# Attention layer: four one-hot buffers in place of two, a re-peeled group loop, and SBUF scopes regrouped by lifetime

A Trainium2 kernel in raw Bass, reviewed for correctness before it was run.

## The reference

~~~python
import numpy as np
import jax
import jax.numpy as jnp
def _softmax(x, axis=-1):
    return jax.nn.softmax(x, axis=axis)
def _gelu(x):
    return jax.nn.gelu(x, approximate=True)
def _silu(x):
    return jax.nn.silu(x)
def _sigmoid(x):
    return jax.nn.sigmoid(x)
def _layernorm(x, axis=-1, eps=1e-05):
    m = jnp.mean(x, axis=axis, keepdims=True)
    v = jnp.var(x, axis=axis, keepdims=True)
    return (x - m) / jnp.sqrt(v + eps)
def _scatter_add(tgt, idx, src, axis=0):
    return tgt.at[idx].add(src)
def _segment_sum(src, seg, n):
    return jax.ops.segment_sum(src, seg, n)
kernel_name = 'mk_gnn_preln_d2_gnn_r8_703ef8'
def setup_inputs(seed: int=0):
    np.random.seed(seed)
    _w = jnp.asarray
    def _rec_inputs():
        import jax
        import jax.numpy as jnp
        _gk = jax.random.key(seed)
        x = -0.000124 + 1 * jax.random.normal(jax.random.fold_in(_gk, 1), (6250, 256), jnp.float32)
        _s = jax.random.randint(jax.random.fold_in(_gk, 2), (50000,), 0, 6250, jnp.int32)
        _d = jax.random.randint(jax.random.fold_in(_gk, 3), (50000,), 0, 6250, jnp.int32)
        _loop = jnp.arange(6250, dtype=jnp.int32)
        src = jnp.concatenate([_s, _d, _loop])
        dst = jnp.concatenate([_d, _s, _loop])
        _o = jnp.argsort(dst, stable=True)
        src = src[_o]
        dst = dst[_o]
        edge_weight = jax.random.uniform(jax.random.fold_in(_gk, 12), (106250,), jnp.float32, 0.0, 0.999999)
        return (x, src, dst, edge_weight)
    x, src, dst, edge_weight = _rec_inputs()
    def _L0_gnn_setup():
        import jax, jax.numpy as jnp
        import numpy as np
        N_NODES = 18870
        N_EDGES = 150000
        DIM = 256
        EPS = 1e-05
        def _layer_norm(x, g, b):
            mu = jnp.mean(x, axis=-1, keepdims=True)
            var = jnp.mean(jnp.square(x - mu), axis=-1, keepdims=True)
            return (x - mu) * jax.lax.rsqrt(var + EPS) * g + b
        def _gcn_conv(x, edge_index, edge_weight, W, b):
            n = x.shape[0]
            row, col = (edge_index[0], edge_index[1])
            loop = jnp.arange(n, dtype=row.dtype)
            row = jnp.concatenate([row, loop])
            col = jnp.concatenate([col, loop])
            ew = jnp.concatenate([edge_weight, jnp.ones((n,), dtype=x.dtype)])
            deg = jax.ops.segment_sum(ew, col, num_segments=n)
            dis = jnp.where(deg > 0, jax.lax.rsqrt(jnp.where(deg > 0, deg, 1.0)), 0.0)
            norm = dis[row] * ew * dis[col]
            h = x @ W.T
            msg = h[row] * norm[:, None]
            out = jax.ops.segment_sum(msg, col, num_segments=n)
            return out + b
        def _block(x, edge_index, edge_weight, g, bln, W, b):
            h = _layer_norm(x, g, bln)
            h = _gcn_conv(h, edge_index, edge_weight, W, b)
            h = jax.nn.relu(h)
            return x + h
        key = jax.random.key(seed)
        ks = jax.random.split(key, 8)
        s = 0.05
        return {'x': jax.random.normal(ks[0], (N_NODES, DIM), dtype=jnp.float32), 'edge_index': jax.random.randint(ks[1], (2, N_EDGES), 0, N_NODES, dtype=jnp.int64) if jax.config.jax_enable_x64 else jax.random.randint(ks[1], (2, N_EDGES), 0, N_NODES).astype(jnp.int32), 'edge_weight': jax.random.uniform(ks[2], (N_EDGES,), dtype=jnp.float32), 'ln6_g': jnp.ones((DIM,), jnp.float32), 'ln6_b': jnp.zeros((DIM,), jnp.float32), 'W6': jax.random.normal(ks[3], (DIM, DIM), jnp.float32) * s, 'b6': jnp.zeros((DIM,), jnp.float32), 'ln7_g': jnp.ones((DIM,), jnp.float32), 'ln7_b': jnp.zeros((DIM,), jnp.float32), 'W7': jax.random.normal(ks[4], (DIM, DIM), jnp.float32) * s, 'b7': jnp.zeros((DIM,), jnp.float32), 'Wp': jax.random.normal(ks[5], (DIM, DIM), jnp.float32) * s, 'bp': jnp.zeros((DIM,), jnp.float32)}
    _L0_gnn_all = _L0_gnn_setup()
    _L0_gnn_in = {k: v for k, v in _L0_gnn_all.items() if k in ('ln6_g', 'ln6_b', 'W6', 'b6', 'ln7_g', 'ln7_b', 'W7', 'b7', 'Wp', 'bp')}
    del _L0_gnn_all
    def _L1_gnn_setup():
        import jax, jax.numpy as jnp
        import numpy as np
        N = 1250
        E = 40000
        IN = 256
        H = 4
        C1 = 64
        C2 = 256
        def _segment_softmax(logits, seg, n):
            m = jax.lax.stop_gradient(jax.ops.segment_max(logits, seg, num_segments=n))
            e = jnp.exp(logits - m[seg])
            s = jax.ops.segment_sum(e, seg, num_segments=n)
            return e / (s[seg] + 1e-16)
        def _prelu(x, a):
            return jnp.where(x > 0, x, a * x)
        key = jax.random.key(seed)
        ks = jax.random.split(key, 12)
        g = lambda k, shp: jax.random.normal(k, shp, jnp.float32) * 0.05
        return {'x': jax.random.normal(ks[0], (N, IN), jnp.float32), 'edge_index': jax.random.randint(ks[1], (2, E), 0, N), 'gat_W': g(ks[2], (IN, H * C1)), 'att_src': g(ks[3], (H, C1)), 'att_dst': g(ks[4], (H, C1)), 'gat_bias': jnp.zeros((H * C1,), jnp.float32), 'prelu1_a': jnp.full((H * C1,), 0.25, jnp.float32), 'Wq': g(ks[5], (H * C1, C2)), 'bq': jnp.zeros((C2,), jnp.float32), 'Wk': g(ks[6], (H * C1, C2)), 'bk': jnp.zeros((C2,), jnp.float32), 'Wv': g(ks[7], (H * C1, C2)), 'bv': jnp.zeros((C2,), jnp.float32), 'Wskip': g(ks[8], (H * C1, C2)), 'bskip': jnp.zeros((C2,), jnp.float32), 'prelu2_a': jnp.full((C2,), 0.25, jnp.float32)}
    _L1_gnn_all = _L1_gnn_setup()
    _L1_gnn_in = {k: v for k, v in _L1_gnn_all.items() if k in ('gat_W', 'att_src', 'att_dst', 'gat_bias', 'prelu1_a', 'Wq', 'bq', 'Wk', 'bk', 'Wv', 'bv', 'Wskip', 'bskip', 'prelu2_a')}
    del _L1_gnn_all
    return {'x': x, 'src': src, 'dst': dst, 'edge_weight': edge_weight, 'L0_gnn_ln6_g': _L0_gnn_in['ln6_g'], 'L0_gnn_ln6_b': _L0_gnn_in['ln6_b'], 'L0_gnn_W6': _L0_gnn_in['W6'], 'L0_gnn_b6': _L0_gnn_in['b6'], 'L0_gnn_ln7_g': _L0_gnn_in['ln7_g'], 'L0_gnn_ln7_b': _L0_gnn_in['ln7_b'], 'L0_gnn_W7': _L0_gnn_in['W7'], 'L0_gnn_b7': _L0_gnn_in['b7'], 'L0_gnn_Wp': _L0_gnn_in['Wp'], 'L0_gnn_bp': _L0_gnn_in['bp'], 'L1_gnn_gat_W': _L1_gnn_in['gat_W'], 'L1_gnn_att_src': _L1_gnn_in['att_src'], 'L1_gnn_att_dst': _L1_gnn_in['att_dst'], 'L1_gnn_gat_bias': _L1_gnn_in['gat_bias'], 'L1_gnn_prelu1_a': _L1_gnn_in['prelu1_a'], 'L1_gnn_Wq': _L1_gnn_in['Wq'], 'L1_gnn_bq': _L1_gnn_in['bq'], 'L1_gnn_Wk': _L1_gnn_in['Wk'], 'L1_gnn_bk': _L1_gnn_in['bk'], 'L1_gnn_Wv': _L1_gnn_in['Wv'], 'L1_gnn_bv': _L1_gnn_in['bv'], 'L1_gnn_Wskip': _L1_gnn_in['Wskip'], 'L1_gnn_bskip': _L1_gnn_in['bskip'], 'L1_gnn_prelu2_a': _L1_gnn_in['prelu2_a']}
def reference(x, src, dst, edge_weight, L0_gnn_ln6_g, L0_gnn_ln6_b, L0_gnn_W6, L0_gnn_b6, L0_gnn_ln7_g, L0_gnn_ln7_b, L0_gnn_W7, L0_gnn_b7, L0_gnn_Wp, L0_gnn_bp, L1_gnn_gat_W, L1_gnn_att_src, L1_gnn_att_dst, L1_gnn_gat_bias, L1_gnn_prelu1_a, L1_gnn_Wq, L1_gnn_bq, L1_gnn_Wk, L1_gnn_bk, L1_gnn_Wv, L1_gnn_bv, L1_gnn_Wskip, L1_gnn_bskip, L1_gnn_prelu2_a):
    import jax
    import jax.numpy as jnp
    def _L0_gnn_ref(x, edge_index, edge_weight, ln6_g, ln6_b, W6, b6, ln7_g, ln7_b, W7, b7, Wp, bp):
        import jax, jax.numpy as jnp
        import numpy as np
        N_NODES = 18870
        N_EDGES = 150000
        DIM = 256
        EPS = 1e-05
        def _layer_norm(x, g, b):
            mu = jnp.mean(x, axis=-1, keepdims=True)
            var = jnp.mean(jnp.square(x - mu), axis=-1, keepdims=True)
            return (x - mu) * jax.lax.rsqrt(var + EPS) * g + b
        def _gcn_conv(x, edge_index, edge_weight, W, b):
            n = x.shape[0]
            row, col = (edge_index[0], edge_index[1])
            loop = jnp.arange(n, dtype=row.dtype)
            row = jnp.concatenate([row, loop])
            col = jnp.concatenate([col, loop])
            ew = jnp.concatenate([edge_weight, jnp.ones((n,), dtype=x.dtype)])
            deg = jax.ops.segment_sum(ew, col, num_segments=n)
            dis = jnp.where(deg > 0, jax.lax.rsqrt(jnp.where(deg > 0, deg, 1.0)), 0.0)
            norm = dis[row] * ew * dis[col]
            h = x @ W.T
            msg = h[row] * norm[:, None]
            out = jax.ops.segment_sum(msg, col, num_segments=n)
            return out + b
        def _block(x, edge_index, edge_weight, g, bln, W, b):
            h = _layer_norm(x, g, bln)
            h = _gcn_conv(h, edge_index, edge_weight, W, b)
            h = jax.nn.relu(h)
            return x + h
        x = _block(x, edge_index, edge_weight, ln6_g, ln6_b, W6, b6)
        x = _block(x, edge_index, edge_weight, ln7_g, ln7_b, W7, b7)
        return x @ Wp.T + bp
    def _L1_gnn_ref(x, edge_index, gat_W, att_src, att_dst, gat_bias, prelu1_a, Wq, bq, Wk, bk, Wv, bv, Wskip, bskip, prelu2_a):
        import jax, jax.numpy as jnp
        import numpy as np
        N = 1250
        E = 40000
        IN = 256
        H = 4
        C1 = 64
        C2 = 256
        def _segment_softmax(logits, seg, n):
            m = jax.lax.stop_gradient(jax.ops.segment_max(logits, seg, num_segments=n))
            e = jnp.exp(logits - m[seg])
            s = jax.ops.segment_sum(e, seg, num_segments=n)
            return e / (s[seg] + 1e-16)
        def _prelu(x, a):
            return jnp.where(x > 0, x, a * x)
        n = x.shape[0]
        loops = jnp.arange(n)
        src = jnp.concatenate([edge_index[0], loops])
        dst = jnp.concatenate([edge_index[1], loops])
        h = (x @ gat_W).reshape(n, H, C1)
        a_src = jnp.einsum('nhc,hc->nh', h, att_src)
        a_dst = jnp.einsum('nhc,hc->nh', h, att_dst)
        logits = jax.nn.leaky_relu(a_src[src] + a_dst[dst], negative_slope=0.2)
        alpha = _segment_softmax(logits, dst, n)
        msg = h[src] * alpha[:, :, None]
        x1 = jax.ops.segment_sum(msg, dst, num_segments=n).reshape(n, H * C1) + gat_bias
        x1 = _prelu(x1, prelu1_a)
        q = x1 @ Wq + bq
        k = x1 @ Wk + bk
        v = x1 @ Wv + bv
        s2, d2 = (edge_index[0], edge_index[1])
        scale = 1.0 / jnp.sqrt(jnp.float32(C2))
        logits2 = jnp.einsum('ec,ec->e', q[d2], k[s2]) * scale
        alpha2 = _segment_softmax(logits2, d2, n)
        out = jax.ops.segment_sum(v[s2] * alpha2[:, None], d2, num_segments=n)
        out = out + x1 @ Wskip + bskip
        return _prelu(out, prelu2_a)
    edge_index = jnp.stack([src, dst])
    h = jnp.maximum(_layernorm(x, axis=-1), 0.0)
    x = x + _L0_gnn_ref(h, edge_index, edge_weight, L0_gnn_ln6_g, L0_gnn_ln6_b, L0_gnn_W6, L0_gnn_b6, L0_gnn_ln7_g, L0_gnn_ln7_b, L0_gnn_W7, L0_gnn_b7, L0_gnn_Wp, L0_gnn_bp)
    h = jnp.maximum(_layernorm(x, axis=-1), 0.0)
    x = x + _L1_gnn_ref(h, edge_index, L1_gnn_gat_W, L1_gnn_att_src, L1_gnn_att_dst, L1_gnn_gat_bias, L1_gnn_prelu1_a, L1_gnn_Wq, L1_gnn_bq, L1_gnn_Wk, L1_gnn_bk, L1_gnn_Wv, L1_gnn_bv, L1_gnn_Wskip, L1_gnn_bskip, L1_gnn_prelu2_a)
    return x
_drawn_inputs = setup_inputs
def setup_inputs(seed=0):
    import zlib
    import numpy as np
    out = dict(_drawn_inputs(seed))
    spreads = {'L0_gnn_ln6_g': (1.0, 0.6),
     'L0_gnn_ln6_b': (0.0, 0.1),
     'L0_gnn_b6': (0.0, 0.1),
     'L0_gnn_ln7_g': (1.0, 0.6),
     'L0_gnn_ln7_b': (0.0, 0.1),
     'L0_gnn_b7': (0.0, 0.1),
     'L0_gnn_bp': (0.0, 0.1),
     'L1_gnn_gat_bias': (0.0, 0.1),
     'L1_gnn_prelu1_a': (0.25, 0.6),
     'L1_gnn_bq': (0.0, 2.0),
     'L1_gnn_bk': (0.0, 2.0),
     'L1_gnn_bv': (0.0, 0.1),
     'L1_gnn_bskip': (0.0, 0.1),
     'L1_gnn_prelu2_a': (0.25, 0.6)}
    factors = {'L1_gnn_att_src': 8.0, 'L1_gnn_att_dst': 29.269, 'L1_gnn_Wq': 21.854, 'L1_gnn_Wk': 8.0}
    for name, (base, spread) in spreads.items():
        noise = np.random.default_rng([zlib.crc32(name.encode()), seed]).standard_normal(out[name].shape)
        drawn = base * np.exp(spread * noise) if base else spread * noise
        out[name] = jnp.asarray(drawn.astype(out[name].dtype))
    for name, factor in factors.items():
        out[name] = (out[name] * factor).astype(out[name].dtype)
    return out
~~~

## The kernel before

This version passed the check below.

Parts that the change does not touch are left out, as marked.

~~~python
from contextlib import ExitStack
import concourse.bass as bass
from concourse import mybir
F32 = mybir.dt.float32
I32 = mybir.dt.int32
I16 = mybir.dt.int16
ALU = mybir.AluOpType
ACT = mybir.ActivationFunctionType
P = 128
N = 6250
E = 106250
D = 256
H = 4
HC = D // H
U = 8
GE = U * P
NG = -(-E // GE)
NC = NG * U
NT = -(-N // P)
NP = NT * P
NW = NP + P
ROW = 260
RW = D + 1
AGW = 264
UW = 16
GW = UW * P
NGW = NC // UW
NBW = 4
QW = 4
NLOOP = 8
LN_EPS = 1e-5
BIG = 1.0e30
IOA = bass.IndirectOffsetOnAxis
TW = 6
NCH = -(-NC // P)
TABLE_BITS = (1 << 14) - 1
TABLE_FITS = "the table is worked out from the group's own destinations"
WINDOW_FITS = "a group's windows end less than P nodes after the next group's first node"
class Shared:
    pass
class Tally:
    def __init__(self, eng, sem):
        self.eng, self.sem, self.base, self.k = eng, sem, 0, 0
    def at(self, base):
        self.base, self.k = base, 0
    def chain(self, ins):
        self.k += 1
        ins.then_inc(self.sem, 1)
        self.eng.wait_ge(self.sem, self.base + self.k)
        return ins
def load_pack(nc, m, eng, g):
    both = eng.value_load(m.ctw[0:1, bass.ds(g * TW + TW - 1, 1)]) & TABLE_BITS
    bounded = lambda v, lo, hi: nc.s_assert_within(v, lo, hi, skip_runtime_bounds_check_because=TABLE_FITS)
    return bounded(both & 63, 1, NT), bounded(both >> 6, 0, NT)
def semaphores(nc, c, tag):
# ... lines 56 to 59 left out
    def sem(name):
        sems.append(nc.alloc_semaphore(tag + name))
        return sems[-1]
    c.callback(release)
    return sem
def hold(m, eng):
    eng.sem_inc(m.held[str(eng.engine)], 1)
def window_start(nc, d0, i):
    return nc.s_assert_within(d0 + i * P, 0, NP - 1, skip_runtime_bounds_check_because=WINDOW_FITS)
def load_wide(nc, m, eng, g, keys):
    lim = {"d0": (0, 0, N - 1), "nwin": (1, 1, NT), "base": (2, 0, NGW + NT), "last": (3, 0, N - 1), "xb": (4, 0, NT)}
    return [nc.s_assert_within(eng.value_load(m.ctw[0:1, bass.ds(g * TW + k, 1)]) & TABLE_BITS, lo, hi,
                               skip_runtime_bounds_check_because=TABLE_FITS)
            for k, lo, hi in (lim[n] for n in keys)]
def first_layer(nc, m, a):
    TB = 4
    NTB = NGW // TB
    A = 8
    B = P // A
    LB = 7
    NLB = NT // LB
    GC = 8
    NGC = -(-NGW // GC)
    CW = D + 2
    LD, ST, KN = 32, 32, 10
    NH = NBW * UW
    assert NTB * TB == NGW and NLB * LB == NT
    with ExitStack() as c:
        tag = "g1_"
        sb = lambda n, s, d=F32: c.enter_context(nc.sbuf_tensor(tag + n, s, d))
        sem = semaphores(nc, c, tag)
        psb = lambda n: c.enter_context(nc.psum_tensor(tag + n, [P, 512], F32))
        G = sb("G", [P, NBW, UW, CW])
        with ExitStack() as ids_only:
            dstR = ids_only.enter_context(nc.sbuf_tensor(tag + "dstR", [P, NC], I32))
# ... lines 95 to 116 left out
        with ExitStack() as rows_only:
            h = rows_only.enter_context(nc.sbuf_tensor(tag + "h", [P, NT, RW], F32))
# ... lines 119 to 123 left out
        psW = c.enter_context(nc.psum_tensor(tag + "psW", [P, 2, 512], F32))
# ... lines 125 to 142 left out
        WLOADS = ((m.w6, "W6T"), (m.w7, "W7T"), (m.wp, "WpT"), (m.wv, "Wv"), (m.wsk, "Wskip"))
        NWL = len(WLOADS) + len(m.ROWS) + 1
# ... lines 145 to 172 left out
                    pool.indirect_dma_start(G[:, b, u, 0:width], None, m.t1,
                                            IOA(ap=m.srcI[:, g * UW + u:g * UW + u + 1], axis=0)).then_inc(s_g[b][u // QW], 16)
        @block.sync
        def _(sp):
            for j in range(1, NLB, 2):
                sp.dma_start(h[:, batch(j), 0:D], rows(a["x"])[:, batch(j), :]).then_inc(s_x[j], 16)
            sp.dma_start(m.srcI[:], a["src_cols"]).then_inc(s_si, 16)
            with nc.allow_non_contiguous_dma(reason="first destination of each group"):
                sp.dma_start(d0w[0:1, 0:NGW], a["ends"][0:1, :, 0]).then_inc(s_ld, 16)
            sp.dma_start(m.wF[:, 0:NC], a["w_cols"]).then_inc(s_ld, 16)
            sp.dma_start(dstR[:], a["dst_cols"]).then_inc(s_ld, 16)
            sp.wait_ge(s_set, 2)
            sp.dma_start(m.t1[NP:NW, :], zrow[:, 0, 0:RW]).then_inc(s_z1, 16)
            for j in range(NLB):
                sp.wait_ge(s_nrm2, j + 1)
                sp.dma_start(rows(m.t1)[:, batch(j), :], h[:, batch(j), :]).then_inc(s_t1[j], 16)
            sp.wait_ge(s_sr16, 1)
            sp.dma_start(m.srow.rearrange("(q e) -> q e", e=P), sr16[:]).then_inc(s_srow, 16)
            for k, n in enumerate(m.ROWS):
                sp.dma_start(m.rows[:, k, :], a[n].partition_broadcast(P)).then_inc(s_w, 16)
            for t_, n in WLOADS:
                sp.dma_start(t_[:], a[n].rearrange("(k p) n -> p k n", p=P)).then_inc(s_w, 16)
            sp.dma_start(m.bsk[:], a["bskip"].rearrange("(a n) -> a n", a=1)).then_inc(s_w, 16)
            def sources(b):
                sp.dma_start(srow[:, b % 2, :], m.srow[b * UW * P:(b + 1) * UW * P].partition_broadcast(P)).then_inc(s_sl[b], 16)
            sp.wait_ge(s_srow, 16)
            sources(0)
            sources(1)
            sp.wait_ge(s_set, 2)
            for t_, n in ((m.t3, AGW), (m.xa, D), (m.sk, D), (m.t2, D), (m.x1, RW), (m.t4, RW), (m.qk, RW)):
                sp.dma_start(t_[NP - P:NW, :].rearrange("(k p) n -> p k n", p=P), zrow[:, :, 0:n]).then_inc(s_z, 16)
            sp.dma_start(m.h0[NP:NW, :], zrow[:, 0, 0:D]).then_inc(s_z, 16)
            sp.wait_ge(s_z, 16 * 8)
            sp.wait_ge(s_sums, 2)
            with nc.allow_non_contiguous_dma(reason="the blocks of a group's own rows and columns"):
                for gi in range(TB):
                    sp.dma_start(m.wsum.rearrange("(t g a b) -> g a t b", g=TB, a=A, b=B)[gi],
                                 sums[gi * A:gi * A + A, :, gi, :]).then_inc(s_wst, 16)
# ... lines 211 to 217 left out
            places = m.relrow.rearrange("(c w e) -> w c e", w=P, e=P)
            sp.dma_start(places[:, 0:NC // P, :], rr[:, 0:NC // P, :]).then_inc(s_z, 16)
            sp.dma_start(places[0:NC % P, NC // P, :], rr[0:NC % P, NC // P, :]).then_inc(s_z, 16)
            sp.wait_ge(s_dis, 1)
            with nc.allow_non_contiguous_dma(reason="a column of the table"):
                sp.dma_start(rows(m.t1)[:, :, D], dis[:]).then_inc(s_col, 16)
            for b in range(2, NBW):
                sp.wait_ge(s_lh, b - 1)
                sources(b)
            sp.wait_ge(s_col, 16)
            sp.wait_ge(s_w, 16 * NWL)
            def load(n, start):
                sp.dma_start(own[:], m.t1[bass.ds(start, P), :]).then_inc(s_own, 16)
# ... lines 231 to 260 left out
        def _(dve):
# ... lines 262 to 315 left out
            for t in range(NTB):
# ... lines 317 to 323 left out
                dve.wait_ge(s_v, y.base + y.k)
                nc.vector.tensor_tensor(four(hi[:, t % 2], A), four(hi[:, t % 2], A), each(m.wF[:, 0:NC], A), ALU.mult).then_inc(s_hi, 1)
            y.chain(nc.vector.memset(zero[:], 0.0))
            y.chain(nc.vector.tensor_tensor(spw[0:1, 0:NGW], d0w[0:1, 1:NGW + 1], d0w[0:1, 0:NGW], ALU.subtract))
# ... lines 328 to 387 left out
            for k in range(NGC):
# ... lines 389 to 398 left out
                if k == 0:
                    dve.wait_ge(s_pt, 1)
                nc.vector.tensor_tensor(hi3, hi3, each(psT[:, 0:NGW], NT), ALU.mult).then_inc(s_hi2, 1)
            dve.wait_ge(s_mm2, NGC)
            y.chain(nc.vector.tensor_scalar(deg[:], psO[:, 0:NT], 1.0, None, ALU.add))
# ... lines 404 to 660 left out
def second_layer(nc, m, a_in):
# ... lines 662 to 664 left out
    LD, ST, KN = 48, 32, 5
    with ExitStack() as c:
        sb = lambda n, s, d=F32: c.enter_context(nc.sbuf_tensor(tag + n, s, d))
        sem = semaphores(nc, c, tag)
        psb = lambda n: c.enter_context(nc.psum_tensor(tag + n, [P, 512], F32))
        G = sb("G", [P, NBW, UW, D])
# ... lines 671 to 692 left out
        WLOADS = ((gw, "gat_W"), (gwT, "gat_WT"), (att, "att"), (wqT, "WqT"), (wkb, "WkTb"))
# ... lines 694 to 838 left out
        def _(pe):
            def products():
                pe.wait_ge(s_d0, 1)
                nc.tensor.matmul(psG[:, 0:NGW], m.ones[0:1, :], d0f[:], start=True, stop=True).then_inc(s_rel, 1)
                pe.wait_ge(s_w, 16 * (len(WLOADS) + 1))
                for k in range(2):
                    for j in range(2):
# ... lines 846 to 861 left out
            def multiply(n, r, out, rhs, width, ready, done):
                pe.wait_ge(ready, n + 1)
                hold(m, pe)
                nc.tensor.matmul(out[:, 0:width], lt[:, r, 0:P], rhs[:, 0, 0:width], start=True, stop=False)
                nc.tensor.matmul(out[:, 0:width], lt[:, r, P:2 * P], rhs[:, 1, 0:width], start=False, stop=True).then_inc(done, 1)
            def step(n, j):
                if j == 0:
# ... lines 869 to 911 left out
        def _(act):
# ... lines 913 to 923 left out
            def result(n):
# ... lines 925 to 927 left out
                hold(m, act)
                nc.scalar.activation(t3[:], psG[:, 0:AGW], ACT.Copy, scale=rd[:, 0:1]).then_inc(s_res, 1)
            act.wait_ge(s_zero, 1)
            act.sem_inc(s_ev, 1)
            with act.Fori(0, NGW) as k:
                nwin, past = load_pack(nc, m, act, k)
                base = past + k
                with act.Fori(0, nwin) as i:
                    w = base + i
                    node(w)
                    act.wait_ge(s_ohu, (w + 2) * UW)
                    hold(m, act)
                    nc.scalar.activation(stage[:], ps[:, 0:D], ACT.Copy).then_inc(s_ev, 1)
                    result(w)
                act.sem_inc(s_done, 1)
            base, = load_wide(nc, m, act, NGW, ("base",))
            node(base)
            result(base)
def gat_layer(nc, m):
    tag = "g3_"
    LD, ST, NQ = 16, 48, UW // QW
    GL = UW * 16
    SW = HC + 1
    with ExitStack() as c:
        sb = lambda n, s, d=F32: c.enter_context(nc.sbuf_tensor(tag + n, s, d))
        sem = semaphores(nc, c, tag)
        psb = lambda n, s: c.enter_context(nc.psum_tensor(tag + n, s, F32))
        G, Gp = sb("G", [P, NBW, UW, AGW]), sb("Gp", [P, 2, UW, AGW])
        oh, ohT = sb("oh", [P, 2, UW, P]), sb("ohT", [P, UW, P])
        relx, relz, scol, stage = sb("relx", [P, UW]), sb("relz", [P, UW]), sb("scol", [P, H]), sb("stage", [P, AGW])
        win, winx, mkr = sb("win", [P, 2, H]), sb("winx", [P, H]), sb("mkr", [H, 2, 3 * (P + 1)])
        relb = sb("relb", [P, 2, UW * P], I16)
        L, F, W, M, W2 = (sb(n, [P, H, UW]) for n in ("L", "F", "W", "M", "W2"))
        T, z, mkx = sb("T", [P, 2, H, UW]), sb("z", [P, H, UW + 1]), sb("mkx", [P, 2, H, UW])
        run, In, Lb, Out = sb("run", [H, P + 1]), sb("In", [H, P]), sb("Lb", [H, P + 1]), sb("Out", [H, P])
        pf, rec, e = sb("pf", [1, H]), sb("rec", [P, AGW]), sb("e", [P, 2, H])
        v, v2, t4, lt, q_ = sb("v", [P, D]), sb("v2", [P, D]), sb("t4r", [P, RW]), sb("lt", [P, 2, P]), sb("q", [P, RW])
        skip = sb("skip", [P, D])
        mx, ls, m2, ab, sm, rs = (sb(n, [P, H]) for n in ("mx", "ls", "m2", "ab", "sm", "rs"))
        psA, psP, ps, psN, psO, psR = (psb("psA", [P, 512]), psb("psP", [P, 512]), psb("ps", [P, 512]), psb("psN", [P, 512]),
                                       psb("psO", [P, 512]), psb("psR", [P, 512]))
        psW, psK = psb("psW", [P, 512]), psb("psK", [P, 512])
        psB = psR[:, 256:256 + 2 * H].rearrange("p (j h) -> p j h", j=2)
        psF = psN[:, 272:272 + H]
        p = psP[:, 0:H * UW].rearrange("p (h u) -> p h u", h=H)
        s_g = [sem(f"gath{b}") for b in range(NBW)]
        s_mk = [sem(f"mk{b}") for b in range(2)]
        s_win = [sem(f"win{b}") for b in range(2)]
        s_rb = [sem(f"rb{b}") for b in range(2)]
        (s_zero, s_relx, s_oh, s_hT, s_pa, s_aq, s_pw, s_agx, s_ev, s_scol, s_pf, s_mkx, s_L, s_F, s_s1, s_rt, s_run, s_Lb, s_In,
         s_s2, s_cpy, s_bt, s_edge, s_W2, s_M, s_z, s_exp, s_lastM, s_gp, s_xch, s_xoh, s_xpa, s_xpu, s_xwin, s_own,
         s_node, s_ex, s_exn, s_e, s_used, s_red, s_x1, s_turn, s_lt, s_prod, s_res, s_st) = (sem(n) for n in (
             "zero", "relx", "oh", "hT", "pa", "aq", "pw", "agx", "ev", "scol", "pf", "mkx", "L", "F", "s1", "rt", "run", "Lb", "In",
             "s2", "cpy", "bt", "edge", "W2", "M", "z", "exp", "lastM", "gp", "xch", "xoh", "xpa", "xpu", "xwin", "own",
             "node", "ex", "exn", "e", "used", "red", "x1", "turn", "lt", "prod", "res", "st"))
        block = c.enter_context(nc.Block())
        heads = lambda t_: t_.rearrange("p u (h c) -> p u h c", h=H)
        uh = lambda t_: t_.rearrange("p h u -> p u h")
        flat = lambda t_: t_.rearrange("p h u -> p (h u)")
        cols = lambda t_, k: t_[:, bass.ds(k * UW, UW)]
        KN = 9
        def passes(eng, body):
            body(0, 0, 0, 0, None)
            with nc.Fori(0, (NGW - 1) // NLOOP, engines=bass.OrderedEngineSet([eng.engine]), hint_back_edge=True) as t:
                past = None
                for j in range(1, NLOOP + 1):
                    past = body(t * NLOOP + j, t * (NLOOP // NBW) + j // NBW, t * (NLOOP // 2) + j // 2, j % NBW, past)
            past = None
            for k in range((NGW - 1) // NLOOP * NLOOP + 1, NGW + 1):
                past = body(k, k // NBW, k // 2, k % NBW, past)
        def parts(k):
            if not isinstance(k, int):
                return True, True, True
            return k < NGW, k >= 1, k + 1 < NGW
        @block.gpsimd
        def _(pool):
            nc.gpsimd.memset(run[:], -BIG)
            nc.gpsimd.memset(Lb[:], -BIG)
            nc.gpsimd.memset(t4[:], 1.0)
            nc.gpsimd.memset(stage[:], 0.0).then_inc(s_zero, 1)
            for g in range(NGW):
                b = g % NBW
                if g >= NBW:
                    pool.wait_ge(s_gp, (g - NBW + 1) * NQ)
                for u in range(UW):
                    pool.indirect_dma_start(G[:, b, u, :], None, m.t3, IOA(ap=m.srcI[:, g * UW + u:g * UW + u + 1],
                                                                           axis=0)).then_inc(s_g[b], 16)
        @block.sync
        def _(sp):
# ... lines 1017 to 1030 left out
            def places(k, b):
                sp.dma_start(relb[:, b % 2, :], m.relrow[bass.ds(k * (UW * P), UW * P)].partition_broadcast(P)).then_inc(s_rb[b % 2], 16)
            def window(k, r):
                d0, = load_wide(nc, m, sp, k, ("d0",))
                sp.dma_start(win[:, r, :], m.t3[bass.ds(d0, P), ROW:AGW]).then_inc(s_win[r], 16)
            def row_masks(k, r):
                sp.dma_start(mkr[:, r, :], m.rmask[bass.ds(k * (3 * (P + 1)), 3 * (P + 1))].partition_broadcast(H)).then_inc(s_mk[r], 16)
            def body(k, kq, kh, b, past):
                logits, agg, lead = parts(k)
                if lead:
# ... lines 1041 to 1048 left out
                if logits:
                    d0, = load_wide(nc, m, sp, k, ("d0",))
                    nwin, xb = load_pack(nc, m, sp, k)
                    with sp.If(nwin > 1):
                        with sp.Fori(1, nwin) as i:
                            sp.wait_ge(s_xpa, xb + i)
                            hold(m, sp)
                            sp.dma_start(winx[:], m.t3[bass.ds(window_start(nc, d0, i), P), ROW:AGW]).then_inc(s_xwin, 16)
                if not isinstance(k, int) or k + 2 < NGW:
                    sp.wait_ge(s_s1, k + 1)
# ... lines 1059 to 1066 left out
                        with sp.Fori(1, nwin) as i:
                            turn(base + i, window_start(nc, d0, i), window_start(nc, d0, i - 1))
            sp.sem_inc(s_xpa, 1)
            sp.sem_inc(s_st, ST)
            for k in range(2):
                places(k, k)
                window(k, k)
            row_masks(0, 0)
            load(0)
            passes(sp, body)
            base, last = load_wide(nc, m, sp, NGW, ("base", "last"))
            store(base, last)
            sp.wait_ge(s_st, (base + 2) * ST)
            hold(m, sp)
        @block.vector
        def _(dve):
            y = Tally(dve, s_node)
            def one_hot(k, b, q):
                if not (isinstance(k, int) and k < 2):
                    dve.wait_ge(s_aq, (k - 2) * NQ + q + 1)
                    hold(m, dve)
                us = slice(q * QW, q * QW + QW)
                nc.vector.tensor_tensor(oh[:, b % 2, us, :], m.iota[:].unsqueeze(1).broadcast_to([P, QW, P]),
                                        relx[:, us].unsqueeze(2).broadcast_to([P, QW, P]), ALU.is_equal).then_inc(s_oh, 1)
            def turned_hot(b, value, q):
                dve.wait_ge(s_rb[b % 2], value)
                hold(m, dve)
                nc.vector.tensor_scalar(ohT[:, q * QW:q * QW + QW, :].rearrange("p u e -> p (u e)"),
                                        relb[:, b % 2, q * QW * P:(q + 1) * QW * P], m.iotap[:, 0:1], None,
                                        ALU.is_equal).then_inc(s_hT, 1)
            def extra_turned(b, i, fill):
                nc.vector.tensor_scalar(ohT[:].rearrange("p u e -> p (u e)"), relb[:, b % 2, :], m.steps[:, bass.ds(i, 1)],
                                        m.iotap[:, 0:1], ALU.subtract, ALU.is_equal).then_inc(s_xoh, 1)
                dve.wait_ge(s_xoh, fill + 1)
                hold(m, dve)
            def extra_hot(k, i, fill, ch):
                nc.vector.tensor_scalar(relz[:], cols(m.relW, k), m.steps[:, bass.ds(i, 1)], None, ALU.subtract).then_inc(s_xch, 1)
                dve.wait_ge(s_xch, ch + 1)
                for u in range(UW):
                    last = nc.vector.tensor_scalar(ohT[:, u, :], m.iota[:], relz[:, u:u + 1], None, ALU.is_equal)
                last.then_inc(s_xoh, 1)
# ... lines 1108 to 1110 left out
            def node_maxima(n):
# ... lines 1112 to 1116 left out
                y.k += 1
                nc.vector.tensor_tensor(ls[:], mine[:, :, HC], rec[:, ROW:AGW], ALU.add).then_inc(s_node, 1)
                y.chain(nc.vector.tensor_scalar(mx[:], sums[:, :, HC], 0.0, -BIG, ALU.is_equal, ALU.mult))
                y.k += 1
# ... lines 1121 to 1125 left out
            def node_factors(n):
# ... lines 1127 to 1132 left out
                y.chain(nc.vector.reciprocal(rs[:], sm[:]))
                nc.vector.tensor_tensor(e[:], e[:], rs[:].unsqueeze(1).broadcast_to([P, 2, H]), ALU.mult).then_inc(s_e, 1)
            def node_rows(n):
                y.at(n * KN + 8)
# ... lines 1137 to 1147 left out
            def node_prelu(n):
                dve.wait_ge(s_st, n * ST + ST)
                hold(m, dve)
                nc.vector.scalar_tensor_tensor(t4[:, 0:D], v[:], 0.0, m.row("prelu1"), ALU.min, ALU.mult).then_inc(s_x1, 1)
                dve.wait_ge(s_x1, n * 2 + 1)
                hold(m, dve)
# ... lines 1154 to 1182 left out
            def weigh(b, q):
                us = slice(q * QW, q * QW + QW)
                part = lambda t_: heads(t_[:, :, 0:ROW])[:, us, :, 0:HC]
                nc.vector.tensor_tensor(part(Gp[:, b % 2]), part(G[:, b]), uh(p)[:, us].unsqueeze(3).broadcast_to([P, QW, H, HC]),
                                        ALU.mult).then_inc(s_gp, 1)
            def body(k, kq, kh, b, past):
                logits, agg, lead = parts(k)
                r = b % 2
# ... lines 1191 to 1205 left out
                if lead:
                    dve.wait_ge(s_oh, k * NQ + NQ)
                    hold(m, dve)
                    nc.vector.tensor_copy(relx[:], cols(m.relW, k + 1)).then_inc(s_relx, 1)
# ... lines 1210 to 1254 left out
                if logits:
# ... lines 1256 to 1258 left out
                    nc.vector.tensor_tensor(T[:], edge.unsqueeze(2).broadcast_to([P, 2, H, UW]),
                                            psB.unsqueeze(3).broadcast_to([P, 2, H, UW]), ALU.add).then_inc(s_edge, 1)
                    dve.wait_ge(s_edge, k + 1)
                    if agg:
# ... lines 1263 to 1277 left out
                if logits:
                    if not (isinstance(k, int) and k < 2):
                        dve.wait_ge(s_aq, (k - 1) * NQ)
                    if agg:
                        dve.wait_ge(s_agx, xb1 + 1)
                    hold(m, dve)
                    nc.vector.tensor_tensor(Gp[:, r, :, ROW:AGW], uh(M[:]),
                                            cols(m.lastE, k).unsqueeze(2).broadcast_to([P, UW, H]), ALU.mult).then_inc(s_lastM, 1)
                    dve.wait_ge(s_exp, k + 1)
                    hold(m, dve)
# ... lines 1288 to 1302 left out
        def _(pe):
            def score(k, kh, b, q):
                if q == 0:
                    pe.wait_ge(s_win[b % 2], kh * 16 + 16)
                pe.wait_ge(s_hT, k * NQ + q + 1)
                hold(m, pe)
                for u in range(q * QW, q * QW + QW):
# ... lines 1310 to 1319 left out
            def node_multiply(n):
# ... lines 1321 to 1325 left out
                for j in range(2):
                    nc.tensor.matmul(psK[:, 0:D], lt[:, j, :], m.wsk[:, j, :], start=(j == 0), stop=False)
                nc.tensor.matmul(psK[:, 0:D], m.ones[0:1, :], m.bsk[:], start=False, stop=True).then_inc(s_prod, 1)
            def body(k, kq, kh, b, past):
                logits, agg, lead = parts(k)
                b1 = (b - 1) % 2
                nwin1, xb1, n1 = 1, 0, 0
                if agg:
                    nwin1, xb1 = past or load_pack(nc, m, pe, k - 1)
                    n1 = xb1 + (k - 1)
                def add(q):
                    if q == 0:
                        pe.wait_ge(s_ev, n1 + 1)
                        pe.wait_ge(s_pw, k)
                    pe.wait_ge(s_gp, (k - 1) * NQ + q + 1)
                    hold(m, pe)
                    for u in range(q * QW, q * QW + QW):
                        if u == UW - 1:
                            pe.wait_ge(s_scol, k)
                            for h in range(H):
                                nc.tensor.matmul(ps[0:1, h * SW:h * SW + SW], scol[:, h:h + 1], stage[:, h * SW:h * SW + SW],
                                                 start=False, stop=False)
                        last = nc.tensor.matmul(ps[:, 0:AGW], oh[:, b1, u, :], Gp[:, b1, u, :], start=(u == 0), stop=(u == UW - 1))
                    last.then_inc(s_aq, 1)
                if agg:
                    pe.wait_ge(s_exp, k)
                    hold(m, pe)
                    nc.tensor.matmul(psF, m.ones[0:1, :], pf[:], start=True, stop=True).then_inc(s_pf, 1)
                    nc.tensor.matmul(psW[:], m.ident[:], m.rows[:, 0:2, :], start=True, stop=True)
                nwin, xb = load_pack(nc, m, pe, k)
                if logits:
                    with pe.If(nwin > 1):
                        with pe.Fori(1, nwin) as i:
                            e0 = xb + i - 1
                            pe.wait_ge(s_xoh, xb + xb1 + i)
                            hold(m, pe)
                            pe.wait_ge(s_xwin, e0 * 16 + 16)
                            hold(m, pe)
                            for u in range(UW):
                                last = nc.tensor.matmul(psA[:, u * H:u * H + H], ohT[:, u, :], winx[:], start=True, stop=True)
                            last.then_inc(s_xpa, 1)
# ... lines 1367 to 1408 left out
        def _(act):
# ... lines 1410 to 1429 left out
            def finish(n):
                act.wait_ge(s_red, n + 1)
                hold(m, act)
                nc.scalar.activation(stage[:], ps[:, 0:AGW], ACT.Copy).then_inc(s_ev, 1)
            def masks(k):
                nc.scalar.activation(mkx[:], m.mk01[:, bass.ds(k, 1)].rearrange("p a j u -> p (a j) u")
                                     .unsqueeze(2).broadcast_to([P, 2, H, UW]), ACT.Copy).then_inc(s_mkx, 1)
            def body(k, kq, kh, b, past):
                logits, agg, lead = parts(k)
                nwin1, xb1, n1 = 1, 0, 0
# ... lines 1440 to 1451 left out
                if logits:
# ... lines 1453 to 1458 left out
                    if not (isinstance(k, int) and k < 2):
                        act.wait_ge(s_aq, (k - 1) * NQ)
                    if agg:
                        act.wait_ge(s_agx, xb1 + 1)
                    hold(m, act)
                    nc.scalar.activation(heads(Gp[:, b % 2, :, 0:ROW])[:, :, :, HC], uh(z[:, :, 0:UW]), ACT.Exp).then_inc(s_pw, 1)
                if agg:
                    act.wait_ge(s_aq, k * NQ)
                    finish(n1)
                if agg:
# ... lines 1469 to 1489 left out
def transformer_layer(nc, m):
    tag = "g4_"
    LD, ST, NQ = 32, 16, UW // QW
    GL = QW * 16
    with ExitStack() as c:
        sb = lambda n, s, d=F32: c.enter_context(nc.sbuf_tensor(tag + n, s, d))
        sem = semaphores(nc, c, tag)
        psb = lambda n, s: c.enter_context(nc.psum_tensor(tag + n, s, F32))
        G = sb("G", [P, NBW, UW, RW])
# ... lines 1499 to 1523 left out
        cols = lambda t_, k: t_[:, bass.ds(k * UW, UW)]
        def passes(eng, body):
            past = None, None
            for k in range(3):
# ... lines 1528 to 1541 left out
        def _(pool):
# ... lines 1543 to 1545 left out
            for g in range(NGW):
# ... lines 1547 to 1549 left out
                for u in range(UW):
                    if g >= NBW and u % QW == 0:
                        pool.wait_ge(s_aq, (g - NBW) * NQ + u // QW + 1)
                    pool.indirect_dma_start(G[:, b, u, :], None, m.t4, IOA(ap=m.srcI[:, g * UW + u:g * UW + u + 1],
                                                                           axis=0)).then_inc(s_g[b][u // QW], 16)
# ... lines 1555 to 1843 left out
        def _(pe):
# ... lines 1845 to 1850 left out
            def node_multiply(n):
# ... lines 1852 to 1855 left out
                last.then_inc(s_prod, 1)
            def body(k, kq, kh, b, past):
                logits, chain, agg, lead = parts(k)
                b2, r, r1 = (b - 2) % NBW, b % 2, (b - 1) % 2
# ... lines 1860 to 1864 left out
                def score(u):
                    if u % QW == 0:
                        pe.wait_ge(s_hT, k * NQ + u // QW + 1)
                    if u >= 2 or not (isinstance(k, int) and k == 0):
                        pe.wait_ge(s_pu, k * UW + u - 1)
                    nc.tensor.matmul(psA[:, u % 2, 0:RW], ohT[:, u, :], win[:, r, :], start=True, stop=True).then_inc(s_pa, 1)
                def add(u):
                    if u % QW == 0:
                        pe.wait_ge(s_gp, (k - 2) * NQ + u // QW + 1)
                    if u == UW - 1:
                        pe.wait_ge(s_ev, n2 + 1)
# ... lines 1876 to 1879 left out
                    if u % QW == QW - 1:
                        last.then_inc(s_aq, 1)
                def row_turn():
                    pe.wait_ge(s_s1, k)
# ... lines 1884 to 1891 left out
                def carry_factor():
                    pe.wait_ge(s_exp, k)
                    hold(m, pe)
                    nc.tensor.matmul(psF, m.ones[0:1, :], p[0:1, r1, UW:UW + 1], start=True, stop=True).then_inc(s_pf, 1)
                if agg:
                    with pe.If(nwin2 < 2):
# ... lines 1898 to 1916 left out
                if logits:
                    with pe.If(nwin > 1):
                        with pe.Fori(1, nwin) as i:
# ... lines 1920 to 1923 left out
                            for u in range(UW):
                                if u >= 2:
                                    pe.wait_ge(s_xpu, e0 * (UW + 1) + u - 1)
                                    hold(m, pe)
                                nc.tensor.matmul(psA[:, u % 2, 0:RW], ohx[:, u, :], winx[:], start=True, stop=True).then_inc(s_xpa, 1)
                            pe.wait_ge(s_xpu, e0 * (UW + 1) + UW)
                            hold(m, pe)
# ... lines 1931 to 1950 left out
        def _(act):
# ... lines 1952 to 1955 left out
            def finish(n, r):
                act.wait_ge(s_x1, n + 1)
                hold(m, act)
                nc.scalar.activation(stage[:], ps[:, r, 0:RW], ACT.Copy).then_inc(s_ev, 1)
            def weigh(us, src, r, s_to):
                for u in us:
                    last = nc.scalar.activation(src[:, u, :], src[:, u, :], ACT.Copy, scale=p[:, r, u:u + 1])
                last.then_inc(s_to, 1)
            def weigh_quad(q, b, r):
                weigh(range(q * QW, q * QW + QW), oh[:, b], r, s_gp)
            def body(k, kq, kh, b, past):
                logits, chain, agg, lead = parts(k)
                b1, r1, r = (b - 1) % 4, (b - 1) % 2, b % 2
# ... lines 1969 to 1988 left out
                if agg:
                    act.wait_ge(s_aq, (k - 1) * NQ)
                    finish(n2, r)
                if agg:
                    with act.If(nwin2 > 1):
                        with act.Fori(1, nwin2) as i:
                            act.wait_ge(s_xoh, xb + nwin - 1 + xb2 + i)
                            hold(m, act)
                            weigh(range(UW), ohx, r, s_xop)
                            node(n2 + i)
                            act.wait_ge(s_agx, xb2 + i + 1)
                            hold(m, act)
                            finish(n2 + i, r)
                return nwin, xb
            act.wait_ge(s_zero, 1)
            act.sem_inc(s_ev, 1)
            passes(act, body)
            base, = load_wide(nc, m, act, NGW, ("base",))
            node(base)
def build(nc, a, out):
    with ExitStack() as c:
        sb = lambda n, s, d=F32: c.enter_context(nc.sbuf_tensor(n, s, d))
        m = Shared()
        m.ROWS = ("g6", "c6", "b6", "g7", "c7", "b7", "bp", "gat_bias", "prelu1", "prelu2", "bv")
        m.ident, m.ones, m.iota = sb("ident", [P, P]), sb("ones", [P, P]), sb("iota", [P, P])
        m.iotap, m.eps = sb("iotap", [P, 1]), sb("eps", [P, 1])
        m.srcI, m.relW = sb("srcI", [P, NC], I32), sb("relW", [P, NC + UW])
        m.mk01, m.mkFL = sb("mk01", [P, NGW, 2, UW]), sb("mkFL", [P, NGW, 2, UW])
        m.steps, m.rcolW = sb("steps", [P, NT]), sb("rcolW", [P, NGW + 1])
        m.ctw = sb("ctw", [1, NGW * TW + TW], I32)
        m.wv, m.wsk = (sb(n, [P, 2, D]) for n in ("wv", "wsk"))
        m.bsk = sb("bsk", [1, D])
        m.rows = sb("rows", [P, len(m.ROWS), D])
        m.row = lambda n: m.rows[:, m.ROWS.index(n), :]
        dram = lambda n, s: nc.dram_tensor(n, s, F32, kind="Internal").ap()
        m.x, m.out = a["x"], out
        m.xa, m.h0, m.t2, m.sk = (dram(n, (NW, D)) for n in ("xa", "h0", "t2", "sk"))
        m.t1, m.x1 = dram("t1", (NW, RW)), dram("x1", (NW, RW))
        m.wsum, m.degd = dram("wsum", (NGW * P,)), dram("degd", (NP,))
        m.t3, m.t4, m.qk = dram("t3", (NW, AGW)), dram("t4", (NW, RW)), dram("qk", (NW, RW))
        m.rmask = dram("rmask", (NGW * 3 * (P + 1),))
        m.srow = nc.dram_tensor("srow", (NBW * UW * P,), I16, kind="Internal").ap()
        m.relrow = nc.dram_tensor("relrow", (NCH * P * P,), I16, kind="Internal").ap()
        m.held = {str(e.engine): c.enter_context(nc.semaphore(f"held{k}"))
                  for k, e in enumerate((nc.sync, nc.scalar, nc.vector, nc.tensor, nc.gpsimd))}
        with ExitStack() as first:
            sb = lambda n, s, d=F32: first.enter_context(nc.sbuf_tensor(n, s, d))
            m.lastE, m.wF, m.first = sb("lastE", [P, NC]), sb("wF", [P, NC + UW]), sb("first", [P, NT])
            m.w6, m.w7, m.wp = (sb(n, [P, 2, D]) for n in ("w6", "w7", "wp"))
            m.gw, m.wqk, m.bqk = sb("gw", [P, 2, AGW]), sb("wqk", [P, 2, D + 1]), sb("bqk", [1, D + 1])
            first_layer(nc, m, a)
            second_layer(nc, m, a)
            gat_layer(nc, m)
        transformer_layer(nc, m)
def kernel(**inputs):
    import numpy as np
    import concourse.bacc as bacc
    from concourse.bass_utils import run_bass_kernel_spmd as run
    i = {k: np.asarray(v) for k, v in inputs.items()}
    L0 = lambda n: i["L0_gnn_" + n]
    L1 = lambda n: i["L1_gnn_" + n]
    pad = NC * P - E
    dst = np.concatenate([np.full(1, -2, np.int32), i["dst"], np.full(pad, -1, np.int32), np.full(1, -3, np.int32)])
    src = np.concatenate([i["src"], np.zeros(pad, np.int32)])
    w = np.concatenate([i["edge_weight"], np.zeros(pad, np.float32)])
    cols = lambda v: np.ascontiguousarray(v.reshape(NGW, P, UW).transpose(1, 0, 2).reshape(P, NC))
    per = lambda v, e: v.reshape(NGW, P, UW)[:, :, e]
    after = per(dst[2:], UW - 1).copy()
    after[:, -1] = -3
    ends = np.stack([per(dst[1:-1], 0), per(dst[1:-1], UW - 1), per(dst[:-2], 0), after])
# ... lines 2059 to 2074 left out
    aps = {k[:-3]: nc.dram_tensor(k, v.shape, mybir.dt.from_np(v.dtype), kind="ExternalInput").ap() for k, v in ins.items()}
    out = nc.dram_tensor("out", (NW, D), F32, kind="ExternalOutput").ap()
# ... lines 2077 to 2079 left out
~~~

## The change

The attention layer's node one-hots `oh` get a ring of `NBW` slots, so the Vector engine can build them further ahead of the aggregation matmuls and waits only for the group four back. The group loop peels its first three groups so that the dynamic part starts where the new ring distance applies. To pay for the larger buffer, the row constants, weights and edge factors that only the two convolution layers use move into an inner scope that is released before the attention layer allocates. The constant rows are reordered so that the four needed later stay in a small resident tensor.

~~~diff
--- before.py
+++ after.py
@@ -187,10 +187,10 @@
                 sp.wait_ge(s_nrm2, j + 1)
                 sp.dma_start(rows(m.t1)[:, batch(j), :], h[:, batch(j), :]).then_inc(s_t1[j], 16)
             sp.wait_ge(s_sr16, 1)
             sp.dma_start(m.srow.rearrange("(q e) -> q e", e=P), sr16[:]).then_inc(s_srow, 16)
-            for k, n in enumerate(m.ROWS):
-                sp.dma_start(m.rows[:, k, :], a[n].partition_broadcast(P)).then_inc(s_w, 16)
+            for n in m.ROWS:
+                sp.dma_start(m.row(n), a[n].partition_broadcast(P)).then_inc(s_w, 16)
             for t_, n in WLOADS:
                 sp.dma_start(t_[:], a[n].rearrange("(k p) n -> p k n", p=P)).then_inc(s_w, 16)
             sp.dma_start(m.bsk[:], a["bskip"].rearrange("(a n) -> a n", a=1)).then_inc(s_w, 16)
             def sources(b):
@@ -952,9 +952,9 @@
         sb = lambda n, s, d=F32: c.enter_context(nc.sbuf_tensor(tag + n, s, d))
         sem = semaphores(nc, c, tag)
         psb = lambda n, s: c.enter_context(nc.psum_tensor(tag + n, s, F32))
         G, Gp = sb("G", [P, NBW, UW, AGW]), sb("Gp", [P, 2, UW, AGW])
-        oh, ohT = sb("oh", [P, 2, UW, P]), sb("ohT", [P, UW, P])
+        oh, ohT = sb("oh", [P, NBW, UW, P]), sb("ohT", [P, UW, P])
         relx, relz, scol, stage = sb("relx", [P, UW]), sb("relz", [P, UW]), sb("scol", [P, H]), sb("stage", [P, AGW])
         win, winx, mkr = sb("win", [P, 2, H]), sb("winx", [P, H]), sb("mkr", [H, 2, 3 * (P + 1)])
         relb = sb("relb", [P, 2, UW * P], I16)
         L, F, W, M, W2 = (sb(n, [P, H, UW]) for n in ("L", "F", "W", "M", "W2"))
@@ -986,15 +986,17 @@
         flat = lambda t_: t_.rearrange("p h u -> p (h u)")
         cols = lambda t_, k: t_[:, bass.ds(k * UW, UW)]
         KN = 9
         def passes(eng, body):
-            body(0, 0, 0, 0, None)
-            with nc.Fori(0, (NGW - 1) // NLOOP, engines=bass.OrderedEngineSet([eng.engine]), hint_back_edge=True) as t:
+            past = None
+            for k in range(3):
+                past = body(k, k // NBW, k // 2, k % NBW, past)
+            with nc.Fori(0, (NGW - 6) // NLOOP, engines=bass.OrderedEngineSet([eng.engine]), hint_back_edge=True) as t:
                 past = None
-                for j in range(1, NLOOP + 1):
+                for j in range(3, NLOOP + 3):
                     past = body(t * NLOOP + j, t * (NLOOP // NBW) + j // NBW, t * (NLOOP // 2) + j // 2, j % NBW, past)
             past = None
-            for k in range((NGW - 1) // NLOOP * NLOOP + 1, NGW + 1):
+            for k in range((NGW - 6) // NLOOP * NLOOP + 3, NGW + 1):
                 past = body(k, k // NBW, k // 2, k % NBW, past)
         def parts(k):
             if not isinstance(k, int):
                 return True, True, True
@@ -1081,13 +1083,13 @@
         @block.vector
         def _(dve):
             y = Tally(dve, s_node)
             def one_hot(k, b, q):
-                if not (isinstance(k, int) and k < 2):
-                    dve.wait_ge(s_aq, (k - 2) * NQ + q + 1)
+                if not (isinstance(k, int) and k < NBW):
+                    dve.wait_ge(s_aq, (k - NBW) * NQ + q + 1)
                     hold(m, dve)
                 us = slice(q * QW, q * QW + QW)
-                nc.vector.tensor_tensor(oh[:, b % 2, us, :], m.iota[:].unsqueeze(1).broadcast_to([P, QW, P]),
+                nc.vector.tensor_tensor(oh[:, b % NBW, us, :], m.iota[:].unsqueeze(1).broadcast_to([P, QW, P]),
                                         relx[:, us].unsqueeze(2).broadcast_to([P, QW, P]), ALU.is_equal).then_inc(s_oh, 1)
             def turned_hot(b, value, q):
                 dve.wait_ge(s_rb[b % 2], value)
                 hold(m, dve)
@@ -1344,9 +1346,9 @@
                             pe.wait_ge(s_scol, k)
                             for h in range(H):
                                 nc.tensor.matmul(ps[0:1, h * SW:h * SW + SW], scol[:, h:h + 1], stage[:, h * SW:h * SW + SW],
                                                  start=False, stop=False)
-                        last = nc.tensor.matmul(ps[:, 0:AGW], oh[:, b1, u, :], Gp[:, b1, u, :], start=(u == 0), stop=(u == UW - 1))
+                        last = nc.tensor.matmul(ps[:, 0:AGW], oh[:, (b - 1) % NBW, u, :], Gp[:, b1, u, :], start=(u == 0), stop=(u == UW - 1))
                     last.then_inc(s_aq, 1)
                 if agg:
                     pe.wait_ge(s_exp, k)
                     hold(m, pe)
@@ -2008,19 +2010,20 @@
 def build(nc, a, out):
     with ExitStack() as c:
         sb = lambda n, s, d=F32: c.enter_context(nc.sbuf_tensor(n, s, d))
         m = Shared()
-        m.ROWS = ("g6", "c6", "b6", "g7", "c7", "b7", "bp", "gat_bias", "prelu1", "prelu2", "bv")
+        m.ROWS = ("gat_bias", "prelu1", "prelu2", "bv", "g6", "c6", "b6", "g7", "c7", "b7", "bp")
+        m.LATER = 4
         m.ident, m.ones, m.iota = sb("ident", [P, P]), sb("ones", [P, P]), sb("iota", [P, P])
         m.iotap, m.eps = sb("iotap", [P, 1]), sb("eps", [P, 1])
         m.srcI, m.relW = sb("srcI", [P, NC], I32), sb("relW", [P, NC + UW])
         m.mk01, m.mkFL = sb("mk01", [P, NGW, 2, UW]), sb("mkFL", [P, NGW, 2, UW])
         m.steps, m.rcolW = sb("steps", [P, NT]), sb("rcolW", [P, NGW + 1])
         m.ctw = sb("ctw", [1, NGW * TW + TW], I32)
         m.wv, m.wsk = (sb(n, [P, 2, D]) for n in ("wv", "wsk"))
         m.bsk = sb("bsk", [1, D])
-        m.rows = sb("rows", [P, len(m.ROWS), D])
-        m.row = lambda n: m.rows[:, m.ROWS.index(n), :]
+        m.rows = sb("rows", [P, m.LATER, D])
+        m.row = lambda n: m.rows[:, m.ROWS.index(n), :] if n in m.ROWS[:m.LATER] else m.early[:, m.ROWS.index(n) - m.LATER, :]
         dram = lambda n, s: nc.dram_tensor(n, s, F32, kind="Internal").ap()
         m.x, m.out = a["x"], out
         m.xa, m.h0, m.t2, m.sk = (dram(n, (NW, D)) for n in ("xa", "h0", "t2", "sk"))
         m.t1, m.x1 = dram("t1", (NW, RW)), dram("x1", (NW, RW))
@@ -2032,13 +2035,17 @@
         m.held = {str(e.engine): c.enter_context(nc.semaphore(f"held{k}"))
                   for k, e in enumerate((nc.sync, nc.scalar, nc.vector, nc.tensor, nc.gpsimd))}
         with ExitStack() as first:
             sb = lambda n, s, d=F32: first.enter_context(nc.sbuf_tensor(n, s, d))
-            m.lastE, m.wF, m.first = sb("lastE", [P, NC]), sb("wF", [P, NC + UW]), sb("first", [P, NT])
-            m.w6, m.w7, m.wp = (sb(n, [P, 2, D]) for n in ("w6", "w7", "wp"))
+            m.lastE = sb("lastE", [P, NC])
             m.gw, m.wqk, m.bqk = sb("gw", [P, 2, AGW]), sb("wqk", [P, 2, D + 1]), sb("bqk", [1, D + 1])
-            first_layer(nc, m, a)
-            second_layer(nc, m, a)
+            with ExitStack() as convolutions:
+                sb = lambda n, s, d=F32: convolutions.enter_context(nc.sbuf_tensor(n, s, d))
+                m.early = sb("early", [P, len(m.ROWS) - m.LATER, D])
+                m.wF, m.first = sb("wF", [P, NC + UW]), sb("first", [P, NT])
+                m.w6, m.w7, m.wp = (sb(n, [P, 2, D]) for n in ("w6", "w7", "wp"))
+                first_layer(nc, m, a)
+                second_layer(nc, m, a)
             gat_layer(nc, m)
         transformer_layer(nc, m)
 def kernel(**inputs):
     import numpy as np
~~~

## The check

The check is the build for the chip, then a run in the instruction-level simulator with its race detector on. The run must end, and the outputs must be finite and agree with the reference within bounds. The ways it can end:

A. it passes
B. a data race: two accesses to the same memory (SBUF, PSUM or DRAM) that nothing orders, a PSUM bank conflict among them
C. a semaphore race: a wait that different increments can meet, or an increment or clear that is not ordered with a wait and can change what the wait sees
D. deadlock or hang: instructions wait on each other for ever, whether the build finds the cycle, the simulator stops, or the run times out
E. NaN or inf turns up in an output or on the way
F. wrong values: finite, but they differ from the reference by more than the check allows
G. a read of memory that was never written or still holds another tile's data, or an access out of bounds
H. the build refuses the kernel: no space, an operand or instruction that the hardware rules do not allow, or a check of the builder such as low-precision accumulation
I. the chip stops the program with an error

## The review, before the run

Constants: `NC` = 832, `NGW` = 52, `NT` = 49, `NQ` = 4.

**Loop coverage.** The old schedule was group 0, six trips over 1..48, then 49..52. The new one peels 0, 1 and 2. `(52-6)//8` = 5 trips with j = 3..10 cover 3..42, and the tail is `range(43, 53)`. Every body runs once, in order. At j = 10, `kq` = 2t+2, `kh` = 4t+5 and `b` = 2 all agree with k = 8t+10. `past` now passes from body(0) to body(1). Body(0) already reached its return before, and chaining with integer k was already used in the tail.

**Static guards.** With integer k = 1 the skipped `s_aq` waits had value 0. With k = 2 the wait `(k - 1) * NQ` is still emitted. If `one_hot` is called for k itself, the first dynamic value is (3-4)*4+q+1 = -3..0, the same values the old loop had at k = 1. If it is called for k+1, the values start at q+1.

**The `oh` ring.** DVE writes slot `b % NBW`, and PE reads `(b - 1) % NBW` for group k-1. For k = 52, b = 0 gives slot 3 = 51 % 4. Reuse waits for `(k - NBW) * NQ + q + 1`, which is exactly quarter q of group k-4, incremented by the last matmul that reads it. Multi-window extras build their one-hots in `ohT`, so the visible code gives `oh` no other reader. Write before read is unchanged: PE waits on `s_gp`, which DVE raises after the one-hots. All four slots are filled before their first use.

**Ordering lost with the looser wait.** This place deserves the least trust. The old wait also told DVE that group k-2 had been aggregated, and other buffers might have leaned on that.
- `Gp` has its own waits on both writers: `dve.wait_ge(s_aq, (k - 1) * NQ)` and the same on ACT, plus `s_agx`.
- `stage` is written after `act.wait_ge(s_aq, k * NQ)`.
- `scol` carries the factor broadcast in `psF`. Its writer needs `s_pf`, and PE issues that matmul after the previous group's adds.
- DVE's reads of `stage` for the node sums are partly hidden. They cannot have relied on `one_hot` alone. Called for k+1, it is absent from the last two bodies. Called for k, it covers only group k-2, while the node belongs to k-1.

The new wait is weaker, so it adds no cycle and no deadlock.

**Space.** `oh` grows by 2*16*128*4 = 16384 B per partition. Released before the attention layer: `early` 7168, `wF` 3392, `first` 196, and `w6`/`w7`/`wp` 6144, in all 16900 B. The attention layer therefore fits with about 516 B to spare over the old layout. The convolution layers hold the same total as before, and the transformer holds 7168 B less. The nested scopes release in stack order.

**Lifetimes.** The attention layer now overlays `early`, `wF`, `first` and three weights. The loads of `early` and the three weights ended under `sp.wait_ge(s_w, 16 * NWL)` in the first layer. The boundary between layers already protects the second layer's own overlaid tensors. `lastE`, which attention reads, stays outside, as do `wqk` and `bqk`. `wF` is GCN edge weight. No shown line of attention uses `first`. A hidden use of `m.first` in attention would be the other way to fail.

**Row constants.** Indices 4..10 map to 0..6 of a seven-row `early`. `NWL` stays 17. Attention and transformer need `gat_bias`, `prelu1`, `prelu2` and `bv`, all resident. The matmul on `m.rows[:, 0:2, :]` into `psW` still has two loaded rows of 256, and its result appears unused, so the reorder should not change values.

**Numerics.** Sums, order and dtypes are unchanged.

Chances: A 0.87, B 0.04, C 0.01, D 0.02, E 0.01, F 0.02, G 0.01, H 0.02, I 0.00.
Forecast: A

## The result

The version passed the check.

## An earlier try

An earlier version of this change read memory that it had not written, or went out of bounds:

~~~text
RuntimeError: Attempt to read data for DRAM tensor relrow accessed memory that's uninitialized
~~~

From that version to this one:

~~~diff
--- before.py
+++ after.py
@@ -984,24 +984,24 @@
         heads = lambda t_: t_.rearrange("p u (h c) -> p u h c", h=H)
         uh = lambda t_: t_.rearrange("p h u -> p u h")
         flat = lambda t_: t_.rearrange("p h u -> p (h u)")
         cols = lambda t_, k: t_[:, bass.ds(k * UW, UW)]
         KN = 9
         def passes(eng, body):
             past = None
             for k in range(3):
                 past = body(k, k // NBW, k // 2, k % NBW, past)
-            with nc.Fori(0, (NGW - 4) // NLOOP, engines=bass.OrderedEngineSet([eng.engine]), hint_back_edge=True) as t:
+            with nc.Fori(0, (NGW - 6) // NLOOP, engines=bass.OrderedEngineSet([eng.engine]), hint_back_edge=True) as t:
                 past = None
                 for j in range(3, NLOOP + 3):
                     past = body(t * NLOOP + j, t * (NLOOP // NBW) + j // NBW, t * (NLOOP // 2) + j // 2, j % NBW, past)
             past = None
-            for k in range((NGW - 4) // NLOOP * NLOOP + 3, NGW + 1):
+            for k in range((NGW - 6) // NLOOP * NLOOP + 3, NGW + 1):
                 past = body(k, k // NBW, k // 2, k % NBW, past)
         def parts(k):
             if not isinstance(k, int):
                 return True, True, True
             return k < NGW, k >= 1, k + 1 < NGW
         @block.gpsimd
         def _(pool):
             nc.gpsimd.memset(run[:], -BIG)
             nc.gpsimd.memset(Lb[:], -BIG)
~~~

## Which parts matter

Each of these was run through the same check:

- the change without its part at lines 191 to 192 (from `for k, n in enumerate(m.ROWS):`) of the kernel before: was refused by the build ("IndexError: index 4 for dimension 1 is out of range [0, 4) for [128, 4, 256]. Note bass does not support negative indexing. /   line 2084, in kernel: build(nc, aps, out) /   line 2046, in build: first_layer(nc, m, a)")
- the change without its part at lines 990 to 1089 (from `body(0, 0, 0, 0, None)`) of the kernel before: read memory that it had not written, or went out of bounds ("RuntimeError: Attempt to read data for sbuf tensor g3_oh (id: 129) accessed memory that's potentially conflicting with /   - g2_wqT (line 667, ")
- the change without its part at lines 1348 to 1348 (from `last = nc.tensor.matmul(ps[:, 0:AGW], oh[:, b1, u, :], Gp[:, b1, u, :]`) of the kernel before: failed with a data race ("RaceCondition: Single-core race (core 0) / WRITE(g3_oh) without proper synchronization with prior op READ(g3_oh) which is PE instruction #3113, but this WRITE is only synchronized with PE instructions through #3112. / Prior Instruction I-22633 :  PE Matmult out=[dt.float32@g3_ps_set:[[512, 128], [1, 264]]] in=[dt.float32@g3_Gp_set+1056:[[8448, 128], [1, 264]], dt.float32@g3_oh_set+512:[[8192, 128], [1, 128]]] start_tensor_calc=False stop_tensor_calc=False tile_size=(128, 128) tile_position=(0, 0) ")

## Why

The version passed the build and a simulated run with the race detector on. Four places could have broken it.

**End of the dynamic loop.** `parts(k)` returns all true for a dynamic `k`, and the SP guard `if not isinstance(k, int) or k + 2 < NGW:` is likewise open for every dynamic `k`. So no dynamic trip may reach a group whose lookahead leaves the range.
- With `NGW` = 52, `(NGW - 6) // NLOOP` gives 5 trips. The last dynamic group is 4*8 + 10 = 42, and the tail 43..52 has integer `k`, so its guards work.
- The earlier try used `NGW - 4`: 6 trips, last dynamic group 5*8 + 10 = 50. Coverage was still complete, with tail 51 and 52, but 50 + 2 = 52 is past the last group, 51.
- `places(k, b)` reads `m.relrow` from `k * (UW * P)`. For 52 that is 106496.
- The two stores to `relrow` fill 6 * 16384 + 64 * 128 = 106496 elements of the 114688 allocated. Such a read is in bounds but starts at the first unwritten element, which fits the printed `relrow` error.
- The call itself lies in left-out lines. That it is `places(k + 2, ...)` is inferred from the guard and the message.

**The `oh` ring.** Writer slot and reader slot must change together, and the wait may reach back at most as many groups as there are slots. `one_hot` writes `oh[:, b % NBW, us, :]` and PE reads `oh[:, (b - 1) % NBW, u, :]` for group k-1. Quarter q of group g brings `s_aq` to 4g + q + 1, so `(k - NBW) * NQ + q + 1` waits for exactly the last reader of that quarter of the slot.
- The run without the part at lines 990 to 1089 kept the old group loop, the old wait and the old `b % 2` writes beside the four-slot PE read. Slots 2 and 3 were never filled. PE then read `g3_oh` bytes flagged as conflicting with `g2_wqT`, a tensor of the layer before.
- The run without the PE edit kept `oh[:, b1, u, :]` with `b1 = (b - 1) % 2`. Group k-2 then also reads slots 0 or 1, while the writer waits only for group k-4. The detector reported that WRITE against a PE read of `oh` at offset 512, which is slot 0, u = 4. Groups 2 and 3 of every four would also have used the wrong group's one-hots, but the race came first.

**Scopes and row constants.** `oh` grows by 16384 B per partition. `early`, `wF`, `first` and the three weights release 7168 + 3392 + 196 + 6144 = 16900 B before the attention layer allocates. `m.rows` now has four rows, so loading it by position in `m.ROWS` no longer fits, and the loads go through `m.row(n)`. The run that kept `enumerate(m.ROWS)` was refused with an index 4 against `[0, 4)`. The four later names come first in `m.ROWS`, so `m.rows[:, 0:2, :]` still covers two loaded rows.

**The looser wait.** The old wait also told DVE that group k-2 was aggregated. `Gp` keeps its own waits, `dve.wait_ge(s_aq, (k - 1) * NQ)` and its twin on ACT, and ACT copies `ps` to `stage` after `act.wait_ge(s_aq, k * NQ)`. The clean race check supports the rest.

**Not settled.** No run shows whether the 16900 B were needed or whether space was to spare without them. Starting the dynamic loop at group 1, as before, with everything else kept was also not run. Which group's read the printed PE instruction belongs to is not pinned down.

## On a chip

The run shows correct values and ordering in the simulator, not that the deeper ring saves any time; the Trainium skill (Trainium Kernel Development and Optimization) advises profiling on hardware early to find bottlenecks. The change runs no extra matmul and moves no PSUM access to another bank, as the diff shows. Nothing shown covers a run on a chip.

## The review in hindsight

The forecast was right. The deciding step was the ring check: writer slot, reader slot and `(k - NBW) * NQ + q + 1` matched quarter by quarter. The two runs that left out part of that match failed as such a mismatch would: a read of unfilled slots and a data race. The space sum and the `m.row(n)` check also held.

There is one real gap. "Loop coverage" concludes "Every body runs once, in order", and "Static guards" looks only at the low end of the loop. Neither asks whether the last dynamic group may still run code that looks two groups ahead. The earlier try had complete coverage too, groups 3..50 and then 51 and 52, and it still failed. The printed guard `if not isinstance(k, int) or k + 2 < NGW:` was enough to close this: dynamic groups must stay at 49 or below, and 42 does. The review's reasoning as written would have accepted the faulty bound.

## What to carry to other kernels

When a loop is re-peeled, check more than that every index runs once. Find each guard that is decided only for integer indices, such as `k + 2 < NGW`, and compare its limit with the last dynamic index. When a ring is deepened, check writer slot, reader slot and wait distance as one set: here, leaving the writer or the reader side behind gave unfilled slots or a race. When a constant table is split, check every direct index into the old tensor: move it to the new accessor, or show that it still lands on the rows it needs, as was done for `m.rows[:, 0:2, :]`.
